# A change to a kernel

A Trainium2 kernel in Tile. Each change is traced through the code before it is run; then its result is given, and at the end why.

## The inputs

From the reference program:

~~~python
kernel_name = 'mk_conv_seq_d2_conv_nchw256_82dc86'
~~~

The reference program's inputs, by name, type and shape:

~~~text
x: float32 [2, 256, 64, 64]
L0_conv_conv_w: float32 [64, 256, 3, 3]
L0_conv_conv_b: float32 [64]
L0_conv_bn_gamma: float32 [64]
L0_conv_bn_beta: float32 [64]
L0_conv_bn_mean: float32 [64]
L0_conv_bn_var: float32 [64]
L0_conv_prelu_w: float32 [1]
L1_conv_g_w: float32 [128, 256]
L1_conv_g_b: float32 [128]
L1_conv_theta_w: float32 [128, 256]
L1_conv_theta_b: float32 [128]
L1_conv_phi_w: float32 [128, 256]
L1_conv_phi_b: float32 [128]
L1_conv_wf_w: float32 [1, 256]
L1_conv_wf_b: float32 [1]
L1_conv_wz_w: float32 [256, 128]
L1_conv_wz_b: float32 [256]
L1_conv_bn_gamma: float32 [256]
L1_conv_bn_beta: float32 [256]
L1_conv_bn_mean: float32 [256]
L1_conv_bn_var: float32 [256]
~~~

## The kernel

This version passes the check below. Parts that the changes do not touch are left out, as marked.

~~~python
from contextlib import ExitStack
import concourse.bass as bass
from concourse import mybir
from concourse.bass import ds, ts
from concourse.masks import make_identity
from concourse._compat import with_exitstack
F32 = mybir.dt.float32
BF16 = mybir.dt.bfloat16
I32 = mybir.dt.int32
U32 = mybir.dt.uint32
I16 = mybir.dt.int16
AF = mybir.ActivationFunctionType
# ... lines 13 to 16 left out
P = 128
HW = 64
N = HW * HW
CB = 512
NCB = N // CB
NT = N // P
CT = 2
CR = 64
CI = 128
G = 2
# ... lines 27 to 29 left out
UN = 2 * CB
NU = N // UN
# ... lines 32 to 35 left out
CG = CI + 3
# ... lines 37 to 40 left out
PARTS = [(0, 17), (17, 33), (33, 49), (49, 64)]
# ... lines 42 to 60 left out
        self.cost, self.fn, self.rank, self.lat, self.tie = cost, fn, rank, lat, tie
        self.take, self.free = take, free
# ... lines 63 to 65 left out
        self.after = after
# ... lines 67 to 74 left out
class Plan:
    LAG, OWN = 0.2, 0.06
    def __init__(self):
        self.free = {e: 0.0 for e in "PDAGS"}
        self.open = {e: [] for e in "PDAGS"}
        self.count, self.now, self.left = 0, 0.0, 0
    def task(self, cost, fn, rank=0, after=(), lat=0.0, take=None, free=None, **engines):
        self.count += 1
        t = Task(cost, fn, rank, tuple(after), lat, take, free, self.count)
        self.left += 1
        for d in t.after:
            if d.end is None:
                d.users.append(t)
                t.waits += 1
        if not t.waits:
            self.offer(t)
        return t
# ... lines 92 to 94 left out
    def let_go(self, t, after):
        t.after = tuple(after)
        for d in t.after:
            if d.end is None:
                d.users.append(t)
# ... lines 100 to 103 left out
    def offer(self, t):
        for e in t.cost:
# ... lines 106 to 108 left out
            self.open[e].append(t)
    def begin(self, t, e):
        at = max(t.ready[e], self.free[e])
        if t.take:
            r = t.take.ring
            if len(r.holds) >= r.n:
                f = r.holds[-r.n].freed
                if f is None:
                    return None
                at = max(at, f + self.LAG)
        return at
    def pick(self, e):
        best = None
        for t in self.open[e]:
            at = self.begin(t, e)
# ... lines 124 to 130 left out
    def run(self, until=lambda: False):
        while self.left and not until():
# ... lines 133 to 141 left out
            if t.take:
                t.take.ring.holds.append(t.take)
# ... lines 144 to 155 left out
def sparse_path(ctx: ExitStack, tc, a, out, rows_i):
# ... lines 157 to 161 left out
    one = ctx.enter_context(tc.tile_pool(name="one", bufs=1))
    room = ctx.enter_context(tc.tile_pool(name="room", bufs=1))
    work = ctx.enter_context(tc.tile_pool(name="work", bufs=2))
    small = ctx.enter_context(tc.tile_pool(name="small", bufs=1))
    dram = ctx.enter_context(tc.tile_pool(name="dram", bufs=1, space=DRAM))
    ps_sim = ctx.enter_context(tc.tile_pool(name="ps_sim", bufs=3, space=PSUM))
# ... lines 168 to 176 left out
    xs = []
    for b in range(B):
        x_sb = xpool.tile([P, CT, N], F32, name=f"x_{b}")
        xv = x[b].rearrange("(k p) n -> p k n", p=P)
        for r0, r1 in PARTS:
            for kc in range(CT):
                cols = ds(r0 * HW, (r1 - r0) * HW)
                nc.sync.dma_start(out=x_sb[:, kc, cols], in_=xv[:, kc, cols])
        xs.append(x_sb)
# ... lines 186 to 195 left out
    tp = room.tile([P, 4, CT * P], F32, name="tp", tag="S6")
# ... lines 197 to 220 left out
        nc.tensor.matmul(pw[:, 0, CT : CT + 1], lhsT=wb[:, 0], rhs=vci[:, 0:1], start=True, stop=False)
        nc.tensor.matmul(pw[:, 0, CT : CT + 1], lhsT=wb[:, 1], rhs=vci[:, 1:2], start=False, stop=True)
        nc.vector.tensor_copy(gw_sb[:, :, CI], pw[:, 0, 0:CT])
        nc.vector.tensor_copy(gw_sb[:, :, CI + 1], pw[:, 0, 0:CT])
        nc.vector.tensor_copy(gw_sb[:, :, CI + 2], pw[:, 1, 0:CT])
        nc.vector.tensor_add(gb_sb[:, CI : CI + 1], pw[:, 0, CT : CT + 1], vci[:, 4:5])
        nc.vector.memset(gb_sb[:, CI + 1 : CG], 0.0)
    def weight_biases():
        pc = ps_av.tile([P, CG], F32, name="pc", tag="av")
# ... lines 230 to 236 stand in the diff
        return j // 2 if j % 2 == h else NCB // 2 + j // 2
    us = wu[:, CT * 9 :].rearrange("p (d k y) o -> p d k y o", d=2, k=CT)
    w5 = w_sb.rearrange("p k (y x) o -> p k y x o", x=3)
    def tap_sums():
        for kc in range(CT):
            u, v = us[:, 0, kc], us[:, 1, kc]
            nc.vector.tensor_add(v, w5[:, kc, :, 0], w5[:, kc, :, 2])
            nc.vector.tensor_add(u, v, w5[:, kc, :, 1])
# ... lines 245 to 249 left out
    def pair_of(b, j):
        if j not in vs[b]:
            vs[b][j] = room.tile([P, CT, HW, HH], F32, name=f"v{j}_{b}", tag=f"S{j}")
        return vs[b][j]
    def combine(b, part, on, rank, after):
        r0, r1 = PARTS[part]
        engine = {"D": nc.vector, "G": nc.gpsimd}[on]
        xe = xs[b].rearrange("p k (h w d) -> p k h w d", w=HH, d=2)[:, :, r0:r1]
        x0, x1 = xe[:, :, :, :, 0], xe[:, :, :, :, 1]
        def outer(j, kc):
            v = pair_of(b, j)[:, kc, r0:r1]
# ... lines 261 to 265 left out
        def inner(j, kc):
            v = pair_of(b, j)[:, kc, r0:r1]
# ... lines 268 to 271 left out
        done = {}
        for j, fn, cost in ((0, outer, (0.87, 1.37)), (3, outer, (0.87, 1.37)), (1, inner, (0.67, 1.05)), (2, inner, (0.67, 1.05))):
            for kc in range(CT):
                c = {on: cost[on == "G"]}
                done[j, kc] = plan.task(c, lambda fn=fn, j=j, kc=kc: fn(j, kc), rank, after(kc))
        return done
    def conv(b, parts, rank, ready):
        got_e = {}
        def e_of():
            if not got_e:
                got_e[0] = room.tile([P, NCB, CB], F32, name=f"e_{b}", tag=f"S{4 + b}")
            return got_e[0]
        R = CB // HW
        all_pe, there, copied = [], [], []
        d = {}
        def taps_of(jp, g, n, j, dy):
# ... lines 288 to 290 left out
            for kc in range(CT):
                for h in range(2):
                    r = R * (2 * jp + h)
                    r0, r1 = max(r, 1 - dy), min(r + R, HW + 1 - dy)
                    nc.tensor.matmul(
                        d[jp, g][ts(h, CR), n, (r0 - r) * HH : (r1 - r) * HH],
                        lhsT=taps(j, kc, dy),
                        rhs=v[:, kc, r0 + dy - 1 : r1 + dy - 1],
# ... lines 299 to 305 left out
        def outer(jp):
            c, ps = d[jp, "c"], d[jp, "out"]
            y = d[jp, "y"] = work.tile([P, R * HH, 2], F32, name=f"y_{b}_{jp}", tag="wb")
            nc.vector.scalar_tensor_tensor(y[:, :, 0], ps[:, 0], s0, c[:, 0], ALU.mult, ALU.add)
            nc.vector.scalar_tensor_tensor(y[:, :, 1], ps[:, 1], ns0, c[:, 0], ALU.mult, ALU.add)
        def into_e(jp):
# ... lines 312 to 316 left out
            nc.vector.tensor_scalar(t, y, 0.0, prelu, ALU.min, ALU.mult)
# ... lines 318 to 320 left out
        for jp in range(NCB // 2):
# ... lines 322 to 325 left out
            for g, js in order:
                h = holds[g] = ring_av.hold()
                for n, j in enumerate(js):
                    for dy in (1, 0, 2):
                        after = [ready, *(parts[jp][j, kc] for kc in range(CT))] if dy == 1 else []
                        if n or dy != 1 or g == order[1][0]:
                            after.append(t)
# ... lines 333 to 336 left out
                        all_pe.append(t)
                ends[g] = t
            hc, hy = ring_y.hold(), ring_b.hold()
            t = plan.task({"A": 1.05}, lambda jp=jp: scaled(jp), rank - 30, [ends["in"], ready], take=hc, free=[holds["in"]])
            t = plan.task({"D": 0.96}, lambda jp=jp: outer(jp), rank - 30, [t, ends["out"]], take=hy, free=[holds["out"]])
            t = plan.task({"D": 2.05}, lambda jp=jp: into_e(jp), rank - 30, [t], free=[hc, hy])
            there.append(t)
            copied.append([plan.task({"S": 0.1}, lambda jp=jp, h=h: across(jp, h), rank - 30, [t], lat=2.6) for h in range(2)])
        return e_of, all_pe, there, copied
    def thresholds(b, e_of, there, rank):
        et = dram.tile([N, CR], F32, name=f"et_{b}")
# ... lines 348 to 356 left out
        def copied(jp):
            es = d[jp, "es"] = work.tile([P, 2, 4, CR], F32, name=f"es_{b}_{jp}", tag="wa")
            nc.scalar.copy(es, d[jp, "ps"][:, :, :, 0:CR])
# ... lines 360 to 366 left out
        def limits(jp):
# ... lines 368 to 373 left out
            nc.vector.tensor_scalar(thr, c, 1.0 - SLACK_REL, -1.0 - SLACK, ALU.mult, ALU.add)
            nc.vector.tensor_scalar_mul(both["nthr"][:, ts(jp, 8)], thr, -1.0)
            lim = both["lim"][:, ts(jp, 8)]
            nc.vector.tensor_scalar(lim, c, 1.5 * SLACK_REL, 1.0 + 1.5 * SLACK, ALU.mult, ALU.add)
        limited, saved = [], []
        for jp in range(NCB // 2):
            hs, hy, hb = ring_sim.hold(), ring_y.hold(), ring_b.hold()
            t = plan.task({"P": 0.5}, lambda jp=jp: turned(jp), rank, [there[jp]], take=hs)
            t = plan.task({"A": 0.6}, lambda jp=jp: copied(jp), rank, [t], take=hy, free=[hs])
            v = plan.task({"G": 1.1}, lambda jp=jp: squared(jp), rank, [t], take=hb)
            u = plan.task({"D": 1.2}, lambda jp=jp: limits(jp), rank, [v], free=[hb])
            limited.append(u)
            saved.append(plan.task({"S": 0.2}, lambda jp=jp: stored(jp), rank, [t, v], lat=2.6, free=[hy]))
        return et, both, limited, saved
    def unit(b, e, name, lhs, q):
        ps = ps_sim.tile([P, UN], F32, name=f"{name}_{b}_{q}", tag="sim")
# ... lines 390 to 392 left out
    def survey(b, e_of, both, there, copied, limited, accs, rank, ready):
        d, got_s = {}, {}
        def shared():
            if not got_s:
                got_s["over"] = small.tile([P, NT, NU], F32, name=f"over_{b}", tag="over")
# ... lines 398 to 407 left out
        def pair_product(i, q):
            e = e_of()
            ps = ps_sim.tile([P, UN], F32, name=f"sv{i}_{b}_{q}", tag="sim")
            for h in range(2):
                part = ts(h, CR)
                nc.tensor.matmul(
                    ps[:, ts(h, CB)],
                    lhsT=e[part, slot((i + h) // 4, h), ts((i + h) % 4, P)],
                    rhs=e[part, slot(2 * q + 1, h)],
# ... lines 417 to 420 left out
        def columns(e, i, q, acc, first):
            cols = ds(0 if i < 8 * q else CB, UN if i < 8 * q else CB)
            if e == "A":
                nc.scalar.copy(acc[:, cols], d[i, q][:, cols])
            elif first:
# ... lines 426 to 438 left out
        def turned(q, g, acc):
            ps = d["turn", q, g] = ps_av.tile([P, 4, P], F32, name=f"ct_{b}_{q}_{g}", tag="av")
            for k in range(4):
                nc.tensor.transpose(ps[:, k], acc[:, ts(4 * g + k, P)], ident)
        def column_top(q, g):
            nc.vector.tensor_reduce(got_s["col"][:, ds(8 * q + 4 * g, 4)], d["turn", q, g], AX.X, ALU.max)
        rest, turns, pes, chain = [first], {}, [], {}
# ... lines 446 to 450 left out
        def product_task(i, q, fn, h):
            t = plan.task({"P": 0.87}, fn, next_rank(), [there[q], there[i // 8], *copied[i // 8], *copied[q], first] + pes[-1:], take=h)
            pes.append(t)
            return t
        def columns_task(t, i, q, acc):
            r, half = rank + n / 100.0, i >= 8 * q
            if i == 0:
                cost = {"D": 0.66, "A": 0.6} if half else {"D": 1.22, "A": 1.02}
                before = [first] + turns.get(q - len(accs), [])
                u = plan.task(cost, lambda e: columns(e, i, q, acc, True), r, [t, *before])
# ... lines 461 to 464 left out
        def turn_task(q, g, acc):
            h = ring_av.hold()
            t = plan.task({"P": 0.5}, lambda: turned(q, g, acc), rank - 1, [chain[q]], take=h)
            turns.setdefault(q, []).append(t)
            rest.append(plan.task({"D": 0.7}, lambda: column_top(q, g), rank - 1, [t], free=[h]))
        for q in range(NU):
            acc = accs[q % len(accs)]
            for i in range(8 * q):
# ... lines 473 to 475 left out
                rest.append(
                    plan.task({"A": 1.28}, lambda i=i, q=q: rows_over(i, q), rank + n / 100.0, [u, limited[i // 8]], free=[h])
# ... lines 478 to 480 left out
            for i in range(8 * q, 8 * q + 4):
# ... lines 482 to 484 left out
                rest.append(
                    plan.task(
                        {"D": 1.25, "A": 1.28}, lambda e, i=i, q=q: own_row(e, i, q), rank + n / 100.0, [u, limited[i // 8]],
# ... lines 488 to 491 left out
            for i in range(8 * q + 4, 8 * q + 8, 2):
                h = ring_sim.hold()
                t = product_task(i, q, lambda i=i, q=q: pair_product(i, q), h)
                for k in (i, i + 1):
                    u = plan.task(
                        {"D": 0.73, "A": 0.78}, lambda e, k=k, q=q: own_row(e, k, q), rank + n / 100.0,
                        [t if k == i else u, limited[i // 8]], free=[h] if k > i else [],
                    )
                    rest.append(u)
# ... lines 501 to 512 left out
        return plan.task({"D": 1.85}, listing, rank - 1, rest + limited), lambda: got_s["flag"], pes
    def listed(b, et, flag_of, saved, flagged, got, rank, free_mask, free_ec):
# ... lines 515 to 521 left out
        def places():
            flag, pp = flag_of(), d["pp"]
            keep = d["keep"] = small.tile([NT, P], BF16, name=f"keep_{b}", tag="keep")
            nc.vector.tensor_scalar(keep, pp[0:NT, 2], -1.0, 2.0, ALU.mult, ALU.add)
            run = small.tile([P, NT], F32, name=f"run_{b}", tag="run")
            nc.vector.tensor_tensor_scan(run, onesq[:, 0:NT], pp[:, 1, 0:NT], 0.0, ALU.mult, ALU.add)
# ... lines 528 to 536 left out
            nc.vector.scalar_tensor_tensor(lo, hi, -float(P), pos, ALU.mult, ALU.add)
            off = small.tile([P, NT], F32, name=f"off_{b}", tag="off")
            nc.vector.tensor_scalar(off, flag, -float(2 * N), float(2 * N), ALU.mult, ALU.add)
# ... lines 540 to 545 left out
                ALU.is_equal,
            )
            val = d["val"] = small.tile([P, NT, 3, KB], BF16, name=f"val_{b}", tag="val")
            nc.vector.tensor_mul(val[:, :, 0], ohh, iota[:, 0:NT, None].to_broadcast([P, NT, KB]))
            nc.vector.tensor_scalar(val[:, :, 1], ohh, lane, None, ALU.mult)
            nc.vector.tensor_copy(val[:, :, 2], ohh)
            d["ohl"] = one.tile([P, 2, NT // 8, P], BF16, name=f"ohl_{b}", tag="top")
        def keep_out():
            kd = d["kd"] = dram.tile([1, N], BF16, name=f"kd_{b}")
# ... lines 555 to 561 stand in the diff
            got["mask"] = mask
        def low_places(g):
            nc.vector.tensor_tensor(
                d["ohl"][:, g % 2],
                iota[:, None, :].to_broadcast([P, NT // 8, P]),
                d["lo"][:, ts(g, NT // 8), None].to_broadcast([P, NT // 8, P]),
                ALU.is_equal,
            )
        def numbers(g):
# ... lines 571 to 577 left out
        def indices():
# ... lines 579 to 581 left out
            nc.vector.scalar_tensor_tensor(row, lst[:, 0], float(P), lst[:, 1], ALU.mult, ALU.add)
# ... lines 583 to 589 left out
        def fetch_x(k):
            at = bass.IndirectOffsetOnAxis(ap=d["idx"][:, k : k + 1], axis=0)
            nc.gpsimd.indirect_dma_start(
# ... lines 593 to 596 left out
                element_offset=b * N * CT * P,
            )
        def twice():
            nc.scalar.copy(d["eb"][:, :, 1], d["eb"][:, :, 0])
# ... lines 601 to 604 left out
        def e_columns():
            ec = got["ec"] = one.tile([P, KB, P], F32, name=f"ec_{b}", tag="ec")
            nc.scalar.copy(ec, d["pe"])
        def x_scaled(k):
            got["xb"] = xbs[:, b]
            nc.scalar.mul(xbs[:, b, k], xbs[:, b, k], d["lst"][:, 2, k : k + 1])
        T = plan.task
        h, hj, hb, he = ring_av.hold(), ring_av.hold(), ring_b.hold(), ring_av.hold()
        t = T({"P": 0.9}, counts, rank, [flagged], take=h)
        pl = T({"D": 3.0}, places, rank, [t], free=[h])
        k_out = T({"S": 0.1}, keep_out, rank, [pl], lat=2.4)
        masked = T({"S": 0.1}, keep_in, rank, [k_out, *free_mask], lat=6.0)
        mms = []
        for g in range(8):
            t = T({"D": 0.68}, lambda g=g: low_places(g), rank, [pl] + mms[g - 2 : g - 1])
            mms.append(T({"P": 0.15}, lambda g=g: numbers(g), rank, [t] + mms[-1:], take=None if g else hj))
        ix = T({"D": 0.5}, indices, rank, [mms[-1]], free=[hj])
        fe = [T({"G": 1.28}, lambda k=k: fetch_e(k), rank, [ix, *saved], lat=2.6, take=None if k else hb) for k in range(KB)]
        fx = [T({"G": 1.28}, lambda k=k: fetch_x(k), rank, [fe[-1], flagged], lat=2.8) for k in range(KB)]
        t = T({"A": 0.45}, twice, rank, fe)
        t = T({"P": 0.5}, turned, rank, [t], take=he, free=[hb])
# ... lines 626 to 640 stand in the diff
        def product(k, q):
            d[k, q] = unit(b, e_of(), f"rw{k}", lambda h: got["ec"][ts(h, CR), k], q)
        def copied(k, q):
            if k not in zs:
                zs[k] = room.tile([P, N], F32, name=f"z_{b}_{k}", tag=f"S{k or 4 * b}")
            if "mq" not in d:
                d["mq"] = one.tile([P, KB, NU * 8], F32, name=f"mq_{b}", tag="mq")
                d["m8"] = small.tile([P, KB, 8], F32, name=f"m8_{b}", tag="m8")
            nc.scalar.copy(zs[k][:, ts(q, UN)], d.pop((k, q)))
        def top(k, q):
            nc.vector.max(d["mq"][:, k, ts(q, 8)], zs[k][:, ts(q, UN)])
        def threshold(k):
# ... lines 653 to 657 left out
            nc.vector.tensor_tensor_scan(cs, onesq[:, 0:8], z8, -1.0, ALU.mult, ALU.add)
# ... lines 659 to 663 left out
            nc.vector.scalar_tensor_tensor(nb, tau, -1.0, m8[:, k, 0:1], ALU.mult, ALU.subtract)
            nbs[k] = nb
        def relu(e, k, q):
            z = zs[k][:, ts(q, UN)]
            if e == "A":
# ... lines 669 to 671 left out
        done, pes = {}, []
        for k in range(KB):
            tops = []
            for q in range(NU):
                r = rank + (k * NU + q) / 100.0
                h = ring_sim.hold()
                t = plan.task({"P": 0.87}, lambda k=k, q=q: product(k, q), r, [ecs], take=h)
                pes.append(t)
                t = plan.task({"A": 1.02}, lambda k=k, q=q: copied(k, q), r, [t, *free_z(k)], free=[h])
                tops.append(plan.task({"D": 1.23}, lambda k=k, q=q: top(k, q), r, [t]))
            t = plan.task({"D": 1.4}, lambda k=k: threshold(k), rank - 0.2, tops)
# ... lines 683 to 690 stand in the diff
            nc.tensor.matmul(
                pss[j, ct], lhsT=got["xb"][:, k, ts(ct, P)], rhs=got["zs"][k][:, ts(j, CB)],
                start=(k == 0), stop=(k == KB - 1),
            )
        def into(j, ct):
            dst = xs[b][:, ct, ts(j, CB)]
# ... lines 697 to 702 stand in the diff
                    after = [done[k, j // 2], xb_ready[k]] + ([t] if k else [])
                    t = plan.task(
                        {"P": 0.87}, lambda j=j, ct=ct, k=k: product(j, ct, k), rank + (2 * j + ct) / 100.0, after,
                        take=None if k else h,
                    )
                    pes.append(t)
                last[j, ct] = plan.task({"D": 0.75}, lambda j=j, ct=ct: into(j, ct), rank, [t, halves[j // 2, ct]], free=[h])
        return last, pes
    def project(b, ga_of, last, rank):
        projected, d = {}, {}
        def product(m0, m1):
            ps = d[m0] = ps_av.tile([P, 3, CG], F32, name=f"g_{b}_{m0}", tag="av")
            for m in range(m0, m1):
                for kc in range(CT):
                    nc.tensor.matmul(
                        ps[:, m - m0], lhsT=xs[b][:, kc, ts(m, P)], rhs=gw_sb[:, kc, :],
# ... lines 719 to 724 left out
        for m0 in range(0, NT, 3):
            m1 = min(m0 + 3, NT)
            h = ring_av.hold()
            after = [last[j, ct] for j in range(m0 // 4, (m1 - 1) // 4 + 1) for ct in range(CT)]
            t = plan.task({"P": 0.44 * (m1 - m0)}, lambda m0=m0, m1=m1: product(m0, m1), rank, after, take=h)
            t = plan.task({"D": 0.57}, lambda m0=m0, m1=m1: out_of(m0, m1), rank, [t], free=[h])
            for m in range(m0, m1):
                projected[m] = t
        return projected
    def project_in(b, ga, m0, m1):
        ps = ps_sim.tile([P, 2, CB], F32, name=f"g_{b}_{m0}", tag="sim")
        pv = ps[:, :, 0 : 3 * CG].rearrange("p d (m c) -> p d m c", c=CG)
        for m in range(m0, m1):
            for kc in range(CT):
                nc.tensor.matmul(
                    pv[:, (m - m0) // 3, (m - m0) % 3], lhsT=xs[b][:, kc, ts(m, P)], rhs=gw_sb[:, kc, :],
                    start=(kc == 0), stop=(kc == CT - 1),
                )
        def out_of():
            if m1 - m0 < 6:
                nc.vector.tensor_add(
                    ga[:, m0:m1], pv[:, 0, 0 : m1 - m0], gb_sb[:, None, :].to_broadcast([P, m1 - m0, CG])
                )
            else:
                nc.vector.tensor_add(
                    ga[:, m0:m1].rearrange("p (d m) c -> p d m c", d=2), pv,
# ... lines 751 to 753 left out
    def as_row(name, column, t0, nt, rank, after):
# ... lines 755 to 759 left out
        def copied():
            row = work.tile([NT, P], F32, name=f"row_{name}_{t0}", tag="wb")
            nc.scalar.copy(row[0:nt], d["pt"][0:nt])
# ... lines 763 to 767 left out
        t = plan.task({"A": 0.25}, copied, rank, [t], take=hr, free=[h])
        return rd, plan.task({"S": 0.1}, stored, rank, [t], lat=2.2, free=[hr])
    def spread(name, column, dst, t0, nt, rank, after):
        rd, t = as_row(name, column, t0, nt, rank, after)
        def go():
            nc.sync.dma_start(out=dst()[:, ds(t0 * P, nt * P)], in_=rd.to_broadcast((P, nt * P)))
        return plan.task({"S": 0.1}, go, rank, [t], lat=2.27 + nt * 0.1)
    def finish(b, cols, scaled, engine, rank, after, free):
# ... lines 776 to 780 left out
        def product(ct):
            if ct == 0:
                d["z"] = ps_sim.tile([P, CT, CB], F32, name=f"pz_{b}_{cols.start}", tag="sim")
            nc.tensor.matmul(d["z"][:, ct], lhsT=wz_sb[:, ts(ct, P)], rhs=d["y"], start=True, stop=True)
        def last(ct):
            xc = xs[b][:, ct, cols]
            nc.vector.scalar_tensor_tensor(xc, d["z"][:, ct], s1[:, ct : ct + 1], xc, ALU.mult, ALU.add)
        def out_of(ct):
            nc.sync.dma_start(out=ov[:, ct, cols], in_=xs[b][:, ct, cols])
# ... lines 790 to 792 left out
        for ct in range(CT):
            last_one = ct == CT - 1
            t = plan.task({"P": 0.92}, lambda ct=ct: product(ct), rank, [t], take=None if ct else hz, free=[hy] if last_one else [])
            ps.append(t)
        for ct in range(CT):
            t = plan.task({"D": 0.75}, lambda ct=ct: last(ct), rank, [ps[ct]], free=[hz] if ct == CT - 1 else [])
            plan.task({"S": 0.05}, lambda ct=ct: out_of(ct), 50, [t])
    class Ranked:
        def __init__(self, b, ga, R, at):
            self.b, self.ga, self.R, self.at, self.junk = b, ga, R, at, None
            self.key = None if ga is None else ga[:, 0:R, CI + 1]
            self.on_act = []
        def keys(self):
            b, R, ga = self.b, self.R, self.ga
            t = small.tile([P, 4, R], F32, name=f"keys_{b}", tag="keys")
            bs = ga[:, 0:R, CI]
            nc.vector.tensor_mul(t[:, 0], bs, bs)
            nc.vector.tensor_scalar(t[:, 0], t[:, 0], TINY * TINY, 2.0 * TINY, ALU.is_lt, ALU.mult)
# ... lines 811 to 820 left out
            self.kb = self.at("kb", [P, R * P], F32)
            self.cnt = small.tile([P, R, 5], F32, name=f"cnt_{b}", tag=f"cnt{b}")
            nc.vector.memset(self.cnt, 0.0)
            self.rank = small.tile([P, R], U32, name=f"rank_{b}", tag=f"rank{b}")
            self.sg = dram.tile([R * P, CI + 2], F32, name=f"sg_{b}")
            self.tb = dram.tile([R * P + 1, CS], F32, name=f"tb_{b}")
        def first(self):
            zero = work.tile([1, CS], F32, name=f"zero_{self.b}", tag="wb")
            nc.gpsimd.memset(zero, 0.0)
# ... lines 830 to 837 stand in the diff
            n = self.R * P
            for d, (c0, c1) in enumerate(((0, t * P), (t * P, n))):
                if c0 == c1:
                    continue
                if on_act:
                    nc.scalar.activation(
                        self.junk[:, 0, c0:c1], kb[:, c0:c1], AF.Sign, scale=STEEP,
                        bias=self.bound[:, d, t : t + 1], accum_out=cnt[:, t, 3 + d : 4 + d],
                    )
                else:
                    nc.vector.tensor_scalar(
                        self.junk[:, 1, c0:c1], kb[:, c0:c1], self.key[:, t : t + 1], None,
                        (ALU.is_ge, ALU.is_gt)[d], ALU.add, accum_out=cnt[:, t, d : d + 1],
                    )
            if on_act:
                self.on_act.append(t)
        def made(self):
            if self.junk is None:
                self.junk = self.at("junk", [P, 2, self.R * P], BF16)
        def ties(self, t):
            self.made()
            nc.vector.scalar_tensor_tensor(
                self.junk[:, 1, ts(t, P)], self.kb[:, ts(t, P)], self.key[:, t : t + 1], low,
                ALU.is_equal, ALU.mult, accum_out=self.cnt[:, t, 2:3],
            )
        def place(self, t0):
# ... lines 864 to 867 left out
            cnt = self.cnt[:, ds(t0, 4)]
# ... lines 869 to 871 left out
            nc.vector.scalar_tensor_tensor(self.rank[:, ds(t0, 4)], rk[:, 1], 0.5, rk[:, 0], ALU.mult, ALU.add)
        def scatter(self, t):
# ... lines 874 to 876 left out
            rows = nc.gpsimd.indirect_dma_start(
                out=self.sg,
                out_offset=bass.IndirectOffsetOnAxis(ap=self.rank[:, t : t + 1], axis=0),
                in_=self.ga[:, t, 0 : CI + 2],
# ... lines 881 to 906 left out
        def before(self):
# ... lines 908 to 923 left out
        def segments(self, i, a):
            oh = self.oh[i] = work.tile([P, CB], F32, name=f"oh_{self.b}_{i}", tag="wb")
            nc.vector.tensor_scalar(oh, a, self.lim[:, 0:1], None, ALU.is_gt)
            nc.vector.scalar_tensor_tensor(oh, a, self.lim[:, 1:2], oh, ALU.is_le, ALU.mult)
# ... lines 928 to 952 left out
        def taken(self, i, rank, rest=None):
            b, mine, d = self.b, range(4 * i, 4 * i + 4), {}
            def scaled_sums(t):
                rt = self.r[:, t % TH]
                nc.vector.scalar_tensor_tensor(
                    rt[:, 0:CI], rt[:, 0:CI], self.a[:, 0, t : t + 1], rt[:, CI + 1 : CS], ALU.mult, ALU.add
# ... lines 959 to 963 left out
            def scaled(yT):
                ps = d["ps"].rearrange("p t c -> p (t c)")
                if rest is None:
                    nc.scalar.activation(yT, ps, AF.Identity, scale=1.0 / N)
                else:
                    nc.vector.scalar_tensor_tensor(yT, ps, 1.0 / N, rest(i), ALU.mult, ALU.add)
# ... lines 970 to 976 left out
            after = [u] + ([self.then["rests"][i // 2]] if rest else [])
            finish(b, ds(i * CB, CB), scaled, "A" if rest is None else "D", rank, after, h)
        def fetch_task(self, t, rank, after):
            self.fetched[t] = plan.task({"G": 1.27}, lambda: self.fetch(t), rank, after, lat=4.14)
        def begin(self, rank, after, ranked, chained, then, room):
            self.chained, self.then = chained, then
            k = plan.task({"D": 1.65}, self.keys, rank, after)
            hz = ring_b.hold()
            plan.task({"G": 0.2}, self.first, rank, [k], lat=2.3, take=hz, free=[hz])
            sp = spread(f"k{self.b}", lambda: self.key, lambda: self.kb, 0, self.R, rank, [k])
            n = self.R * P
            self.places_done, self.ranked, places = [], [], []
            for t in range(self.R):
                r = ranked + t / 100.0
                u = plan.task(
                    {"D": 0.25 + 0.00107 * n, "A": 0.66 + 0.00083 * n}, lambda e, t=t: self.above(t, e == "A"), r, [sp, *room]
                )
                self.ranked.append(u)
                places += [u, plan.task({"D": 0.36}, lambda t=t: self.ties(t), r + 0.02, [sp, *room])]
                if t % 4 == 3:
                    pl = plan.task({"D": 0.6}, lambda t=t: self.place(t - 3), ranked - 0.7, places)
                    for i in range(t - 3, t + 1):
                        self.places_done.append(plan.task({"G": 1.28}, lambda i=i: self.scatter(i), ranked, [pl], lat=2.3))
                    places = []
            self.chain()
        def chain(self):
# ... lines 1003 to 1011 left out
            po = plan.task({"P": 0.5}, self.before, rk, [t], take=h0)
            stored = []
            for h in range(H):
                t = plan.task({"D": 4.45}, lambda h=h: self.raised(h), rk, [po], free=[h0] if h == H - 1 else [])
                stored.append(plan.task({"S": 0.1}, lambda h=h: self.stored(h), rk, [t], lat=4.14))
            ks = []
            for i in range(NT // 4):
                ab, loaded, let = self.then["ab"](i)
# ... lines 1020 to 1022 left out
                s = plan.task({"D": 1.29}, lambda i=i, ab=ab: self.segments(i, ab()), rk + 0.3, [lims] + loaded + ([s] if i else []), take=ho, free=let)
                pk = plan.task({"P": 1.2}, lambda i=i: self.places(i), rk, [s] + ([pk] if i % 2 else []), take=None if i % 2 else hk, free=[ho])
                if i % 2:
                    ks.append(plan.task({"D": 1.0}, lambda i=i: self.counts(i // 2), rk + 0.2, [pk], free=[hk]))
# ... lines 1027 to 1029 left out
            for i in range(NT // 4):
                self.taken(i, rk, self.then["rest"])
    T = plan.task
    got = [{}, {}]
    def there_at(us):
        return T({"S": 0.0}, lambda: None, -100, [], lat=us)
# ... lines 1036 to 1073 left out
    def part_of_0(part):
        after = lambda kc: [x_there[0][2 * part + kc]]
        done = combine(0, part, "D", -60 + part, after)
        return done
    parts0 = [part_of_0(0)]
    summed = T({"D": 2.7}, tap_sums, -60, [parts0[0][3, 1]])
    for j in (1, 2):
        parts0[0][j, 0] = T({"D": 0.0}, lambda: None, -60, [parts0[0][j, 0], summed])
    ready0 = T({"D": 1.3}, scales, -60, [parts0[0][2, 1]])
    parts0 += [part_of_0(part) for part in range(1, len(PARTS))]
    ready = T({"D": 1.2}, constants, -58, [ready0])
    no_wait = T({"D": 0.0}, lambda: None, -100, [])
    w = T({"D": 2.2}, weights, -40, [ready, there_at(30.0)])
    hw = ring_av.hold()
    w = T({"P": 1.5}, weight_products, -40, [w], take=hw, free=[hw])
    hw = ring_av.hold()
    weighed = T({"P": 1.0}, weight_biases, -40, [w], take=hw, free=[hw])
    e0_of, conv0, there0, copied0 = conv(0, parts0, -30, no_wait)
    et0, both0, limited0, saved0 = thresholds(0, e0_of, there0, -31)
    parts1 = []
    for part in range(len(PARTS)):
# ... lines 1095 to 1108 stand in the diff
            ga0.append(room.tile([P, NT, CG], F32, name="ga_0", tag="S6"))
            r0.ga, r0.key = ga0[0], ga0[0][:, 0:NT, CI + 1]
# ... lines 1111 to 1121 stand in the diff
        def tile(name, shape, dtype):
            tag = rooms[b][name]
            return (room if tag[0] == "S" else one).tile(shape, dtype, name=f"{name}_{b}", tag=tag)
# ... lines 1125 to 1131 stand in the diff
    def a_of_0(i):
        hold = ring_a.hold()
        def go():
            blocks[i] = one.tile([P, CB], F32, name=f"ab_0_{i}", tag=("ec", "top")[i % 2])
            nc.sync.dma_start(out=blocks[i], in_=row0[:, ts(i, CB)].to_broadcast((P, CB)))
        t = plan.task({"S": 0.1}, go, CH0, [row0_there, *rw1] + blocks_on[-1:], lat=4.5, take=hold)
# ... lines 1138 to 1144 stand in the diff
        if not ga1:
            ga1.append(room.tile([P, NT, CG], F32, name="ga_1", tag="S4"))
            r1.ga, r1.key = ga1[0], ga1[0][:, 0:NR, CI + 1]
        return project_in(1, ga1[0], m0, min(m0 + 6, NT))
    projected = {}
    for m0 in range(0, NT, 6):
        early = m0 < 17
        rank = P1 if early else P2
        h, d = ring_sim.hold(), {}
        def product(m0=m0, d=d):
            d["out"] = project1(m0)
        after = attended if m0 == 0 else [projected[m0 - 1]]
        t = plan.task({"P": 0.37 * 2 * (min(m0 + 6, NT) - m0)}, product, rank, after, take=h)
        t = plan.task({"D": 0.9}, lambda d=d: d["out"](), rank, [t], free=[h])
        for m in range(m0, min(m0 + 6, NT)):
            projected[m] = t
    ab1 = []
    def ab1_of(m=None):
        if not ab1:
            ab1.append(room.tile([P, N], F32, name="ab_1", tag="S1"))
        return ab1[0]
    spread1 = [
        spread("a1", lambda: ga1[0][:, :, CI + 2], ab1_of, 8 * q, 8, SP1, [projected[8 * q + 7]]) for q in range(NU)
# ... lines 1168 to 1170 left out
    def pair_f(q, m):
        if not f:
            f.append(room.tile([P, 4, UN], F32, name="f", tag="S2"))
        fm, am, bm = f[0][:, m % 4, :], ab1[0][:, ts(q, UN)], ga1[0][:, m, CI : CI + 1]
        nc.scalar.activation(fm, am, AF.Relu, bias=bm)
    pys = {}
    def pair_py(q, m):
        if m == NR:
            pys[q] = ps_sim.tile([P, UN], F32, name=f"py_{q}", tag="sim")
# ... lines 1180 to 1187 left out
    def pair_rest(q):
        if not rests:
            rests.append(room.tile([P, N], F32, name="rest", tag="S5"))
        nc.scalar.activation(rests[0][:, ts(q, UN)], pys[q], AF.Identity, scale=1.0 / N)
    rest_tasks = []
    prev = []
    for q in range(NU):
        hq = ring_sim.hold()
        for m in range(NR, NT):
# ... lines 1197 to 1204 stand in the diff
            "ab": lambda i: (lambda: ab1[0][:, ts(i, CB)], [spread1[i // 2], turn1], []),
            "rest": lambda i: rests[0][:, ts(i, CB)],
            "rests": rest_tasks,
        },
        attended,
    )
    plan.run()
    pf = ps_av.tile([1, B * (1 + KB)], F32, name="pf", tag="av")
    nc.tensor.matmul(
# ... lines 1214 to 1233 left out
):
# ... lines 1235 to 1238 left out
    one = ctx.enter_context(tc.tile_pool(name="one", bufs=1))
    big = ctx.enter_context(tc.tile_pool(name="big", bufs=4))
    work = ctx.enter_context(tc.tile_pool(name="work", bufs=2))
    small = ctx.enter_context(tc.tile_pool(name="small", bufs=3))
    ps_sim = ctx.enter_context(tc.tile_pool(name="ps_sim", bufs=2, space=PSUM))
# ... lines 1244 to 1265 left out
    xs = []
    for b in range(B):
        x_sb = xpool.tile([P, CT, N], F32, name=f"x_{b}", tag="x")
        xv = x[b].rearrange("(k p) n -> p k n", p=P)
        for q in range(4):
            for kc in range(CT):
                nc.sync.dma_start(out=x_sb[:, kc, ts(q, N // 4)], in_=xv[:, kc, ts(q, N // 4)])
        xs.append(x_sb)
# ... lines 1274 to 1277 left out
    invk = const.tile([P, G, 8], F32, name="invk")
# ... lines 1279 to 1315 left out
    def conv(b):
        x4 = xs[b].rearrange("p k (h w) -> p k h w", w=HW)
        e = one.tile([P, N], F32, name=f"e_{b}", tag="e")
        R = CB // HW
        taps = [(1, 1)] + [(dy, dx) for dy in range(3) for dx in range(3) if (dy, dx) != (1, 1)]
        for j in range(NCB):
# ... lines 1322 to 1324 left out
            for i, (kc, dy, dx) in enumerate(steps):
                r0, r1 = max(R * j, 1 - dy), min(R * j + R, HW + 1 - dy)
                c0, c1 = max(0, 1 - dx), min(HW, HW + 1 - dx)
                nc.tensor.matmul(
                    p3[:, r0 - R * j : r1 - R * j, c0:c1],
                    lhsT=w_sb[:, kc, 3 * dy + dx].rearrange("p d o -> p (d o)"),
                    rhs=x4[:, kc, r0 + dy - 1 : r1 + dy - 1, c0 + dx - 1 : c1 + dx - 1],
# ... lines 1332 to 1337 left out
            nc.vector.tensor_scalar(t, y, 0.0, prelu, ALU.min, ALU.mult)
            nc.vector.scalar_tensor_tensor(e[:, ts(j, CB)], y, 0.0, t, ALU.max, ALU.add)
        return e
    def transposed(b):
        xT = one.tile([P, NT, CT * P], F32, name=f"xT_{b}", tag="xT")
        for i in range(0, NT, 2):
            ps = ps_av.tile([P, 2, CT, P], F32, name=f"tr_{b}_{i}", tag="av")
            for d in range(2):
                for kc in range(CT):
                    nc.tensor.transpose(ps[:, d, kc, :], xs[b][:, kc, ts(i + d, P)], ident)
            nc.scalar.copy(
# ... lines 1349 to 1352 left out
    def similarity(b, e, i, copy):
        s = big.tile([P, N], F32, name=f"s_{b}_{i}", tag="big")
        for q in range(N // (2 * CB)):
            ps = ps_sim.tile([P, 2 * CB], F32, name=f"si_{b}_{i}_{q}", tag="sim")
            for h in range(2):
                nc.tensor.matmul(
                    ps[:, ts(h, CB)],
                    lhsT=e[h * CR : (h + 1) * CR, ts(i, P)],
                    rhs=e[h * CR : (h + 1) * CR, ds(2 * q * CB + h * CB, CB)],
# ... lines 1362 to 1364 left out
            copy(s[:, ts(q, 2 * CB)], ps)
        return s
    def threshold(b, g, z, m8):
        z8 = small.tile([P, G, 8], F32, name=f"z8_{b}_{g}", tag="z8")
        cs = small.tile([P, G, 8], F32, name=f"cs_{b}_{g}", tag="cs")
        for t in range(G):
            nc.vector.tensor_scalar(z8[:, t, :], m8[:, t, :], m8[:, t, 0:1], None, ALU.subtract)
        for t in range(G):
            nc.vector.tensor_tensor_scan(cs[:, t, :], ones, z8[:, t, :], -1.0, ALU.mult, ALU.add)
        nc.vector.tensor_mul(cs, cs, invk)
        tau = small.tile([P, G], F32, name=f"tau_{b}_{g}", tag="tau")
        nc.vector.tensor_reduce(tau, cs, AX.X, ALU.max)
        ntau = small.tile([P, G], F32, name=f"ntau_{b}_{g}", tag="ntau")
        nc.vector.tensor_scalar_mul(ntau, tau, -1.0)
        more = small.tile([P, G], F32, name=f"more_{b}_{g}", tag="more")
        nc.vector.tensor_tensor(more, z8[:, :, 7], tau, ALU.is_gt)
        pf = ps_fl.tile([1, G], F32, name=f"pf_{b}_{g}", tag="fl")
# ... lines 1382 to 1386 left out
        n = nc.values_load(
            rows_i[0:1, 0:1],
            min_val=0,
            max_val=P * G,
# ... lines 1391 to 1395 left out
    def search(b, g, z, ntau):
        lo = small.tile([P, G], F32, name=f"lo_{b}_{g}", tag="lo", bufs=1)
        hi = small.tile([P, G], F32, name=f"hi_{b}_{g}", tag="hi", bufs=1)
        ja = big.tile([P, N], F32, name=f"ja_{b}_{g}", tag="big")
        jb = big.tile([P, N], F32, name=f"jb_{b}_{g}", tag="big")
        nc.vector.memset(lo, -1.0)
        nc.vector.memset(hi, 0.0)
        def tangent(at, root, f, tag):
            nat = small.tile([P, G], F32, name=f"nat{tag}_{b}_{g}", tag="nat", bufs=1)
            cnt = small.tile([P, G], F32, name=f"cnt{tag}_{b}_{g}", tag="cnt", bufs=1)
            nc.vector.tensor_scalar_mul(nat, at, -1.0)
            for t in range(G):
# ... lines 1408 to 1414 left out
            nc.vector.scalar_tensor_tensor(root, f, 1.0, cnt, ALU.subtract, ALU.mult)
            nc.vector.tensor_add(root, root, at)
        f = small.tile([P, G], F32, name=f"f_{b}_{g}", tag="f", bufs=1)
        mid = small.tile([P, G], F32, name=f"mid_{b}_{g}", tag="mid", bufs=1)
        root = small.tile([P, G], F32, name=f"root_{b}_{g}", tag="root", bufs=1)
        with tc.For_i(0, HALVINGS, 1):
# ... lines 1421 to 1424 left out
            nc.vector.tensor_scalar(f, f, 1.0, 4.0, ALU.is_ge, ALU.mult)
# ... lines 1426 to 1429 left out
    def attend(b, xT, g, p, steps):
        for c in steps:
            ct, j = c % CT, c // CT
            ps = ps_av.tile([P, CB], F32, name=f"av_{b}_{g}_{c}", tag="av")
            for t in range(G):
                nc.tensor.matmul(
                    ps,
                    lhsT=xT[:, g * G + t, ts(ct, P)],
                    rhs=p[t][:, ts(j, CB)],
                    start=(t == 0),
                    stop=(t == G - 1),
                )
            dst = xs[b][:, ct, ts(j, CB)]
            nc.vector.tensor_add(dst, ps, dst)
    def layer0(b):
        e = conv(b)
        xT = transposed(b)
        last = None
        for g in range(NT // G + 1):
            if last is not None:
                z, ntau = last
                for t in range(G):
                    nc.scalar.activation(z[t], z[t], AF.Relu, bias=ntau[:, t : t + 1])
            if g < NT // G:
                m8 = small.tile([P, G, 8], F32, name=f"m8_{b}_{g}", tag="m8")
                nm = small.tile([P, G], F32, name=f"nm_{b}_{g}", tag="nm")
                new = []
                for t in range(G):
                    copy = nc.vector.tensor_copy if t == 0 else nc.scalar.copy
                    new.append(similarity(b, e, g * G + t, copy))
                    if last is not None:
                        attend(b, xT, g - 1, z, range(4 * t, 4 * t + 4))
                    nc.vector.max(m8[:, t, :], new[t])
                nc.vector.tensor_scalar_mul(nm, m8[:, :, 0], -1.0)
                for t in range(G):
                    nc.scalar.activation(new[t], new[t], AF.Identity, bias=nm[:, t : t + 1])
                if last is not None:
                    attend(b, xT, g - 1, z, range(8, 16))
                ntau = threshold(b, g, new, m8)
                last = new, ntau
            else:
                attend(b, xT, g - 1, z, range(16))
    def layer1(b):
        x_sb = xs[b]
        ov = out[b].rearrange("(k p) n -> p k n", p=P)
        ga = one.tile([P, NT, CI + 1], F32, name=f"ga_{b}", tag="xT")
        ab = one.tile([P, N], F32, name=f"ab_{b}", tag="e")
        for j in range(NCB):
# ... lines 1478 to 1482 left out
            nc.scalar.copy(ab[:, ts(j, CB)], ps)
        for m in range(NT):
# ... lines 1485 to 1493 left out
            nc.vector.tensor_add(ga[:, m, :], ps[:, 0 : CI + 1], gb_sb)
        QB = 2 * CB
        for q in range(N // QB):
            py = ps_sim.tile([P, QB], F32, name=f"py_{b}_{q}", tag="sim")
            for m in range(NT):
                if m % 4 == 0:
                    f = big.tile([P, 4, QB], F32, name=f"f_{b}_{q}_{m}", tag="big")
                bm = ga[:, m, CI : CI + 1]
                if m % 2 == 0:
                    nc.scalar.activation(f[:, m % 4, :], ab[:, ts(q, QB)], AF.Relu, bias=bm)
                else:
                    nc.vector.tensor_scalar(f[:, m % 4, :], ab[:, ts(q, QB)], bm, 0.0, ALU.add, ALU.max)
                for h in range(2):
                    nc.tensor.matmul(
                        py[:, ts(h, CB)],
                        lhsT=ga[:, m, 0:CI],
# ... lines 1510 to 1513 left out
            for h in range(2):
                yT = work.tile([P, CB], F32, name=f"yT_{b}_{q}_{h}", tag="wa")
                nc.scalar.activation(yT, py[:, ts(h, CB)], AF.Identity, scale=1.0 / N)
                for ct in range(CT):
                    pz = ps_av.tile([P, CB], F32, name=f"pz_{b}_{q}_{h}_{ct}", tag="av")
                    nc.tensor.matmul(pz, lhsT=wz_sb[:, ts(ct, P)], rhs=yT, start=True, stop=True)
                    w = work.tile([P, CB], F32, name=f"w_{b}_{q}_{h}_{ct}", tag="wb")
                    nc.scalar.activation(
                        w, pz, AF.Identity, bias=b1[:, ct : ct + 1], scale=s1[:, ct : ct + 1]
                    )
                    cols = ds(q * QB + h * CB, CB)
                    nc.vector.tensor_add(x_sb[:, ct, cols], w, x_sb[:, ct, cols])
# ... lines 1526 to 1566 left out
~~~

## The check

Each version is built for the chip and then run in the instruction-level simulator with its race detector on. The run must end, and the outputs must be finite and agree with the reference within bounds. A version can fail by a data race, a semaphore race, a deadlock, NaN or inf, wrong values, a read of memory that it has not written, or a refusal by the build. The simulator fills memory that was never written with NaN and refuses most reads of bytes that still belong to an earlier tile. Tile gives a tile its slot at its first write; tiles of one tag take their slots in the order in which the code first writes them, while other ready work may be reordered; a deadlock over slots is found when the kernel is built. The race detector takes semaphore waits and drains, with what follows from them, as order. Queue order serves between TensorE's matmuls and transposes, except in the row-tile case below; on another engine it does not order a compute instruction's write after an earlier compute instruction's read, whatever the distance. It also counts as data races, when nothing orders them, two engines on one PSUM bank and 32-partition quadrant, reads included; two matmuls from different row tiles of one tiling mode into one bank and quadrant; and two Pool instructions in which different Q7 cores both read or both write the same 16 partitions, the cores being counted from each operand's start partition. A wait on an engine's compute instruction covers its earlier compute instructions. Most reads of SBUF or PSUM bytes last written under another tensor's name are refused, padding included.

## Change 1, to the kernel above

~~~diff
--- before.py
+++ after.py
@@ -230,7 +230,7 @@
         for kc in range(CT):
             nc.tensor.matmul(pc, lhsT=wc[:, kc], rhs=gw_sb[:, kc], start=(kc == 0), stop=(kc == CT - 1))
         nc.vector.tensor_sub(gb_sb, gb_sb, pc)
-    DB, CV1, LS, RW0, SV1, RW1, A0, G0, A1, R0, K0, CH0, R1, K1, CH1, P1, P2, SP1, PY, PF = 13.5, 11.59, -11.38, -21.22, -11.5, -7.77, 14.5, -12.16, -19.33, 14.33, -0.92, -6.33, -24.95, -6.8, -0.35, -15.83, -22.49, -13.59, 6.76, -7.17
+    DB, CV1, LS, RW0, SV1, RW1, A0, G0, A1, R0, K0, CH0, R1, K1, CH1, P1, P2, SP1, PY, PF = -6.44, 6.58, -17.08, -17.85, -12.37, -28.89, 2.07, -12.43, -29.38, -19.38, 0.59, -0.1, -12.42, -4.09, 7.06, -16.56, -12.6, 4.39, 8.74, -6.48
     plan = Plan()
     ring_sim, ring_av, ring_y, ring_b = Ring(3), Ring(2), Ring(2), Ring(2)
     def slot(j, h):
@@ -555,7 +555,7 @@
             nc.sync.dma_start(out=kd.rearrange("o (t p) -> (o t) p", p=P), in_=d["keep"])
         def keep_in():
             if b == 0:
-                mask = room.tile([P, N], BF16, name=f"mask_{b}", tag="S6")
+                mask = room.tile([P, N], BF16, name=f"mask_{b}", tag="S3")
             else:
                 mask = one.tile([P, N], BF16, name=f"mask_{b}", tag="wu")
             nc.sync.dma_start(out=mask, in_=d["kd"].to_broadcast((P, N)))
@@ -626,15 +626,6 @@
         ecs = T({"A": 0.6}, e_columns, rank, [t, *free_ec], free=[he])
         xbs_ready = [T({"A": 0.5}, lambda k=k: x_scaled(k), rank + 5, [fx[k]]) for k in range(KB)]
         return ecs, xbs_ready, masked, mms
-    def doubled(b, got, masked, raw, rank):
-        def part(ct, q):
-            xq = xs[b][:, ct, ts(q, UN)]
-            nc.gpsimd.tensor_tensor(out=xq, in0=xq, in1=got["mask"][:, ts(q, UN)], op=ALU.mult)
-        return {
-            (q, ct): plan.task({"G": 2.15}, lambda ct=ct, q=q: part(ct, q), rank, [masked, *raw])
-            for q in range(NU)
-            for ct in range(CT)
-        }
     def rows(b, e_of, got, ecs, rank, free_z):
         d, nbs = {}, {}
         zs = got["zs"] = {}
@@ -683,8 +674,17 @@
             for q in range(NU):
                 done[k, q] = plan.task({"A": 1.16, "D": 0.8}, lambda e, k=k, q=q: relu(e, k, q), rank - 0.1, [t])
         return done, pes
-    def attend(b, got, done, halves, xb_ready, rank):
-        pss, last = {}, {}
+    def attend(b, got, done, masked, xb_ready, rank, doubling):
+        pss, last, halves = {}, {}, {}
+        def part(q, ct):
+            tick = small.tile([P, 4], F32, name=f"tick_{b}_{q}_{ct}", tag="tick")
+            if q:
+                nc.gpsimd.tensor_copy(tick[:, 0:1], xs[b][:, ct, ds(2 * (q - 1) * CB, 1)])
+            elif ct == 0:
+                for z in got["zs"].values():
+                    nc.gpsimd.tensor_copy(tick, z[:, 0:N:UN])
+            xq = xs[b][:, ct, ts(q, UN)]
+            nc.gpsimd.tensor_tensor(out=xq, in0=xq, in1=got["mask"][:, ts(q, UN)], op=ALU.mult)
         def product(j, ct, k):
             if k == 0:
                 pss[j, ct] = ps_av.tile([P, CB], F32, name=f"av_{b}_{j}_{ct}", tag="av")
@@ -697,6 +697,12 @@
             nc.vector.scalar_tensor_tensor(dst, pss.pop((j, ct)), b1[:, ct : ct + 1], dst, ALU.add, ALU.add)
         pes = []
         for j in range(NCB):
+            if j % 2 == 0:
+                for ct in range(CT):
+                    before = [last[j - 2, ct]] if j else done.values()
+                    halves[j // 2, ct] = plan.task(
+                        {"G": 2.3 if j or ct else 2.8}, lambda q=j // 2, ct=ct: part(q, ct), doubling, [masked, *before]
+                    )
             for ct in range(CT):
                 h = ring_av.hold()
                 for k in range(KB):
@@ -830,8 +836,8 @@
             nc.sync.dma_start(out=self.tb[0:1], in_=zero)
         def turn(self):
             self.a = small.tile([P, 2, NT], F32, name=f"a_{self.b}", tag=f"a{self.b}")
-            nc.vector.tensor_copy(self.a[:, 0], self.ga[:, :, CI + 2])
-            nc.vector.tensor_scalar_mul(self.a[:, 1], self.a[:, 0], -1.0)
+            nc.scalar.copy(self.a[:, 0], self.ga[:, :, CI + 2])
+            nc.scalar.mul(self.a[:, 1], self.ga[:, :, CI + 2], -1.0)
         def above(self, t, on_act):
             self.made()
             kb, cnt = self.kb, self.cnt
@@ -1095,14 +1101,13 @@
         parts1.append(combine(1, part, "G", -30, lambda kc, part=part: [x_there[1][2 * part + kc], *conv0]))
     accs0 = [xbs[:, d].rearrange("p k c -> p (k c)") for d in range(B)]
     flagged0, flag0, sv0 = survey(0, e0_of, both0, there0, copied0, limited0, accs0, -24, ready)
-    ecs0, xb0, masked0, ohl0 = listed(0, et0, flag0, saved0, flagged0, got[0], LS, [weighed], [])
     e1_of, conv1, there1, copied1 = conv(1, parts1, CV1, no_wait)
+    ecs0, xb0, masked0, ohl0 = listed(0, et0, flag0, saved0, flagged0, got[0], LS, conv1, [])
     et1, both1, limited1, saved1 = thresholds(1, e1_of, there1, -26)
     done0, rw0 = rows(0, e0_of, got[0], ecs0, RW0, lambda k: conv1)
-    halves0 = doubled(0, got[0], masked0, list(done0.values()), DB)
     flagged1, flag1, sv1 = survey(1, e1_of, both1, there1, copied1, limited1, accs0[1:], SV1, flagged0)
     ecs1, xb1, masked1, ohl1 = listed(1, et1, flag1, saved1, flagged1, got[1], LS, conv1, rw0)
-    last0, at0 = attend(0, got[0], done0, halves0, xb0, A0)
+    last0, at0 = attend(0, got[0], done0, masked0, xb0, A0, DB)
     ga0 = []
     def ga0_of():
         if not ga0:
@@ -1111,11 +1116,10 @@
         return ga0[0]
     projected0 = project(0, ga0_of, last0, G0)
     done1, rw1 = rows(1, e1_of, got[1], ecs1, RW1, lambda k: at0 if k else rw0 + sv0)
-    halves1 = doubled(1, got[1], masked1, list(done1.values()), DB + 1)
-    last1, at1 = attend(1, got[1], done1, halves1, xb1, A1)
+    last1, at1 = attend(1, got[1], done1, masked1, xb1, A1, DB + 1)
     attended = list(last1.values()) + at1
     rooms = [
-        {"kb": "S0", "tab0": "S0", "tab1": "S6", "r": "S0", "junk": "S5"},
+        {"kb": "S0", "tab0": "S0", "tab1": "S6", "r": "S0", "junk": "S3"},
         {"kb": "wu", "tab0": "S3", "r": "S3", "junk": "xb"},
     ]
     def at(b):
@@ -1125,7 +1129,7 @@
         return tile
     r0 = Ranked(0, None, NT, at(0))
     all0 = list(dict.fromkeys(projected0.values()))
-    turn0 = T({"D": 0.3}, r0.turn, R0, all0)
+    turn0 = T({"A": 0.5}, r0.turn, R0, all0)
     row0, row0_there = as_row("a0", lambda: ga0[0][:, :, CI + 2], 0, NT, R0 + 1, all0)
     ring_a = Ring(2)
     blocks = {}
@@ -1138,7 +1142,7 @@
         blocks_on.append(t)
         return lambda: blocks[i], [t], [hold]
     blocks_on = []
-    r0.begin(R0, [turn0], K0, CH0, {"ab": a_of_0, "rest": None}, rw1)
+    r0.begin(R0, [turn0], K0, CH0, {"ab": a_of_0, "rest": None}, conv1)
     ga1 = []
     r1 = Ranked(1, None, NR, at(1))
     def project1(m0):
@@ -1197,8 +1201,8 @@
             t = plan.task({"A": 1.14}, lambda q=q, m=m: pair_f(q, m), PF, [spread1[q], projected[m]] + prev[-4:-3])
             u = plan.task({"P": 1.9}, lambda q=q, m=m: pair_py(q, m), PY, [t] + ([] if m == NR else [u]), take=hq if m == NR else None)
             prev.append(u)
-        rest_tasks.append(plan.task({"A": 0.95}, lambda q=q: pair_rest(q), PF - 1, [u, *r0.ranked], free=[hq]))
-    turn1 = plan.task({"D": 0.3}, r1.turn, R1 + 3, [projected[NT - 1]])
+        rest_tasks.append(plan.task({"A": 0.95}, lambda q=q: pair_rest(q), PF - 1, [u], free=[hq]))
+    turn1 = plan.task({"A": 0.5}, r1.turn, R1 + 3, [projected[NT - 1]])
     r1.begin(
         R1, [projected[NR - 1]], K1, CH1,
         {
~~~

### Trace

1. The hunks in order.
 - The rank constants change.
 - `mask_0` moves from tag S6 to S3 of `room` (bufs=1).
 - `doubled` is removed. Its work becomes `part` inside `attend`, with a new `tick` tile in `small` and one task per (q, ct).
 - `turn` moves from VectorE to ScalarE, and its second result now reads `ga` directly.
 - `listed(0)` is called after `conv(1)` with `free_mask` = `conv1` in place of `[weighed]`.
 - Both `attend` calls take the mask task and a rank.
 - `junk_0` moves from S5 to S3, and the `room` wait of `r0.begin` goes from `rw1` to `conv1`.
 - `turn0` and `turn1` become "A" tasks.
 - `rest_tasks` lose the wait on `r0.ranked`.

2. Constants. They feed only `rank`. Printed data edges still gate a task until its `after` tasks have run, and rings gate PSUM. Ranks can alter the emission order, that of first writes inside one tag included. The order within S3, S5, S6 and S0 is therefore the question.

3. Size of the S3 tiles. `mask_0` is 4096 × 2 = 8192 B. `junk_0` is 2 × 4096 × 2 = 16384 B. `v3_b` is 2·64·32·4 = 16384 B, so the slot already had at least that size. The slot does not grow, and neither do S6 or S5.

4. S3 before the mask. Its occupants are `v3_0`, then `v3_1` (tag `S{j}`, j = 3). `v3_1` is written by `combine(1, ...)` and read by the matmuls of `conv(1)`. `keep_in` now waits for `[k_out, *free_mask]` with `free_mask = conv1`, every PE task of that convolution. The mask's first write is therefore emitted after the last read of `v3_1`. The move of `listed(0)` below `conv(1)` makes the name `conv1` exist at the call.

5. Does a z tile sit in S3? `zs[k]` takes `S{k or 4 * b}`. For b = 0 the tags are S0, S1, S2 and, if KB were 4, S3. In that case `z_0_3` and `mask_0` would both be needed until `attend(0)` in one slot, a certain cycle. The line that sets KB is left out. `accs0` needs 1024 columns from `xbs[:, d]`, which is four blocks of 256 if `xbs` has exactly KB of them. The shape of `xbs` is also left out. The other edits point the opposite way: both new users of S3 wait on `conv1` only, as if no z lived there. The printed lines do not settle it, so the point stays an open risk.

6. S3 after the mask. `junk_0` is named in `made` and first written by its caller, `above` or `ties`. Both wait for `sp`, which waits for `keys`, which follows `turn0` and `all0`. `all0` depends on `last0`, and each `last0` depends on `halves`, the last readers of `mask_0`. So `junk_0` comes after the mask's last read in code order too.

7. S3 for r1: `tab0` and `r` use it. Could `tab0` of r1 be first written before the last `above` of r0? No printed edge from r1's chain names `r0.ranked`, and lines 1003 to 1011 are left out. Ranks: K0 = 0.59 against CH1 = 7.06, so r0's ranking outranks r1's chain if smaller is served first, as `rank - 30` for urgent steps suggests. r0 also starts a whole attend, projection and ranking earlier than r1's chain. An inverted order looks unlikely.

8. S5: `e_1`, then formerly `junk_0`, then `rest`. Now `rest` follows `e_1` directly. `pair_rest` waits for its products, which wait for `spread1` and `projected`, thus `attended`. `attended` follows `done1`, after every `rows(1)` product that reads `e_1`. The dropped `r0.ranked` wait guarded only `junk_0`, no longer there.

9. S6: `tp`, formerly `mask_0`, then `ga_0`, then `tab1` of r0. `tp` belongs to the early setup. `ga_0` is written after `last0`, and Tile still holds it until `tp` is released. Removing the middle occupant removes an edge only.

10. `part`, b = 0. For q = 0, ct = 0, `before` is `done.values()`, a dict view that `*before` unpacks. The loop runs before `into` at j = 0, and `last[j - 2, ct]` at j = 2, 4, 6 exists already. q = 0, ct = 1 has the same `done` wait. q = 1 reads column 2·0·512 = 0 of `xs`, which `into(0, ct)` wrote. q = 3 reads column 2048, written by `into(4, ct)`. Each `into(j)` then waits for `halves[j // 2, ct]`, so the multiply precedes the add.

11. Shapes in `tick`: `z[:, 0:N:UN]` is columns 0, 1024, 2048, 3072, giving [P, 4], which matches. Those columns were written by `copied` and `relu` for each q. The single-column copy writes `tick[:, 0:1]`. Nothing reads `tick`. The successive GpSimd writes use the same partitions and so the same Q7 cores. Tile orders reuse of the slot. For q = 0, ct = 1 the tile is named and never written, so it takes no slot.

12. Legality of the GpSimd work. All operands are SBUF; `tensor_tensor` mixes F32 `xq` with a BF16 mask exactly as the removed code did. Its in-place form is unchanged. The waits lost with `doubled` were `masked` and all of `done`. Both remain for q = 0, and for q > 0 `last[j - 2]` implies products that waited for `done[k, ...]` of the earlier blocks. `xs[b]` columns of q are read by no z work, so none of `done` is needed for the data.

13. `turn` on ScalarE. `nc.scalar.copy` and `nc.scalar.mul` with an immediate take strided SBUF input. The second reads `ga` rather than `a[:, 0]`, which removes a same-engine read-after-write. `ga` has been fully written by `all0`, or by `projected[NT - 1]` for r1, whose chain of products covers earlier m. The negation is exact.

14. PSUM. Rings and tags are unchanged: `av` is still held per (j, ct) and released in `into`. Could the products hold both `av` slots while their `into` waits for `part`? `part(q)` waits for `last[j - 2, ct]`, the previous pair's even j, emitted earlier and holding no later slot. The wait chain only runs backwards, so no cycle forms.

15. Weighing. The riskiest new access is `mask_0` in S3, ordered after `v3_1` by `T({"S": 0.1}, keep_in, rank, [k_out, *free_mask], lat=6.0)` with `conv1`, and before `junk_0` by `all0`. If a z tile lived in S3 the build would meet a deadlock, which ranks first among the failures. The coherent waits speak against that. The forecast is that it passes, with deadlock as the main alternative.

Verdict before the run: it passes the check (chance of passing: 66 in 100).

### Result

The version passed the check.

## Why change 1 passed

A near version deadlocked:

~~~text
DeadlockException: Deadlock detected!
Tile ga_0_1794 (needed by I-1795, InstTensorTensor from kernel.py::728) is waiting for a slot of tag 'S6' of pool 'room' (bufs=1); all of that tag's slots are held by mask_0_1469.
Tile sv5_1_2_1810 (needed by I-1811, InstMatmult from kernel.py::391) is waiting for a slot of tag 'sim' of pool 'ps_sim' (bufs=3); all of that tag's slots are held by sv2_1_2_1788, sv3_1_2_1797, sv4_1_2_1804.
If the tiles on a line above must be live at the same time, raise bufs= for their tag or give some of them another tag.
  line 1567, in kernel: with tile.TileContext(nc) as tc:
~~~

From that version to this one:

~~~diff
--- before.py
+++ after.py
@@ -556,5 +556,5 @@
         def keep_in():
             if b == 0:
-                mask = room.tile([P, N], BF16, name=f"mask_{b}", tag="S6")
+                mask = room.tile([P, N], BF16, name=f"mask_{b}", tag="S3")
             else:
                 mask = one.tile([P, N], BF16, name=f"mask_{b}", tag="wu")
@@ -1102,6 +1102,6 @@
     accs0 = [xbs[:, d].rearrange("p k c -> p (k c)") for d in range(B)]
     flagged0, flag0, sv0 = survey(0, e0_of, both0, there0, copied0, limited0, accs0, -24, ready)
-    ecs0, xb0, masked0, ohl0 = listed(0, et0, flag0, saved0, flagged0, got[0], LS, [weighed], [])
     e1_of, conv1, there1, copied1 = conv(1, parts1, CV1, no_wait)
+    ecs0, xb0, masked0, ohl0 = listed(0, et0, flag0, saved0, flagged0, got[0], LS, conv1, [])
     et1, both1, limited1, saved1 = thresholds(1, e1_of, there1, -26)
     done0, rw0 = rows(0, e0_of, got[0], ecs0, RW0, lambda k: conv1)
~~~

The easiest break is between the last reads of `mask_0` and the first write of `ga_0`. `part` now waits on `[last[j - 2, ct]] if j else done.values()`, so its quarter q = 3 reads the mask only after the attend result of block 4. `project` starts earlier: for m0 = 0, `range(m0 // 4, (m1 - 1) // 4 + 1)` gives block 0 alone.

With both tiles in S6, bufs=1, the first `ga_0` write waits for a mask still needed by later attend work. The message says so: `ga_0` waits for the one slot of S6, which is held by `mask_0`. Likely the later `into` tasks stand behind that VectorE add, closing the cycle; the `sim` line is likely a consequence.

Tag "S3" parts the tiles. The mask then follows `v3_1`, which `[k_out, *free_mask]` with `conv1` covers, and precedes `junk_0`, whose chain starts at `turn0` and so waits for `all0`, every projection. The removed `doubled` waited on `[masked, *raw]` only, so its mask reads did not depend on attend results and gave no such cycle in S6.

The deciding rule, a one-slot tag cannot serve a new tile while the old one's readers depend on work behind it, comes from the message and the code.

On a chip. No chip run of this version is shown, and a pass in the simulator leaves that open.

The trace in hindsight. The forecast was right. Steps 4 and 6 decide it: they order `mask_0` in S3 after `conv1` and before `junk_0`. The S6 danger was missed.

Step 9 is false: "`ga_0` is written after `last0`". The first write, m0 = 0 and m1 = 3, waits for block 0 only, 2 of the 16 `last0` tasks. Its "removes an edge only" understates it: the move removes the cycle the near version met.

Step 14 looked only at waits inside `attend`, leaving out `ga_0`. Step 5 rested on the left-out KB; the pass settles that no z tile of batch 0 blocks the mask in S3. Step 7's order of r0 and r1 in S3 was a guess from ranks and left-out lines; the pass settles that this schedule does not deadlock there.

To carry over. When a tile's readers are made to wait on later stages of a pipeline, check the next tile of its one-slot tag: compute what that tile's very first write waits for, not what its last one does.
